# A change to a kernel

A Trainium2 kernel in raw Bass for eight cores. Each change is traced through the code before it is run; then its result is given, and at the end why.

## The inputs

From the reference program:

~~~python
kernel_name = 'mk_macaron_d1_jaxref_1024_81f2fd'
~~~

The reference program's inputs, by name, type and shape, before any split over the cores:

~~~text
L0_attn_hidden_states: float32 [8, 2048, 1024]
L0_attn_Wq: float32 [1024, 1024]
L0_attn_Wk: float32 [1024, 1024]
L0_attn_Wv: float32 [1024, 1024]
L0_attn_Wg1: float32 [128, 1024]
L0_attn_Wg2: float32 [1024, 128]
L0_attn_g_norm_weight: float32 [1024]
L0_attn_Wo: float32 [1024, 1024]
L0_ffn_q_w: float32 [1024, 1024]
L0_ffn_k_w: float32 [1024, 1024]
L0_ffn_v_w: float32 [64, 1024, 128]
L0_ffn_o_w: float32 [64, 128, 1024]
L0_ffn_sel_v_w: float32 [64, 1024]
L0_ffn_sel_o_w: float32 [64, 1024]
L0_ffn_route_scale: float32 [1]
~~~

## The kernel

This version passes the check below. Parts that the changes do not touch are left out, as marked.

~~~python
import contextlib
import numpy as np
import concourse.bass as bass
import concourse.mybir as mybir
from concourse.bass_utils import run_bass_kernel_spmd
F32 = mybir.dt.float32
BF16 = mybir.dt.bfloat16
AF = mybir.ActivationFunctionType
ALU = mybir.AluOpType
AX = mybir.AxisListType
T = 2048
D = 1024
H = 8
E = 8
NT = 16
ND = 8
VP = 130
# ... lines 18 to 23 left out
class Signal:
    def __init__(self, handle, step):
        self.handle = handle
        self.step = step
        self.n = 0
    def on(self, instruction):
        instruction.then_inc(self.handle, self.step)
        self.n += 1
        return self.n
class Engine:
# ... lines 34 to 36 left out
    def wait_ge(self, signal, count):
        if count > self.past.get(id(signal), 0):
            self.past[id(signal)] = count
            self.e.wait_ge(signal.handle, count * signal.step)
# ... lines 41 to 43 left out
COMPUTE_SIGNALS = (
    "cast",
# ... lines 46 to 52 stand in the diff
    "ke", "kcp", "ksc", "kcy", "klz", "kiz", "qm",
    "sc_ps", "ptm", "kt_ps", "ktt", "oc_ps", "st_ps", "spb", "gb", "og", "gnws",
# ... lines 55 to 57 left out
DMA_SIGNALS = ("ident_in", "const_in", "stg0", "stg1", "stg2", "stg3", "stg4", "stg5", "gsc0", "gsc1", "gbc", "y_out")
class Pieces:
# ... lines 60 to 62 left out
    def add(self, name, pieces):
        first = len(self.all)
# ... lines 65 to 69 left out
def head_slices(din_t, dst, dst0, h):
    out = []
    for g in range(2):
        v = din_t.ap().rearrange("p (c j) -> p c j", c=ND)
        out.append((v[:, g * 4:(g + 1) * 4, h * 128:(h + 1) * 128],
                    dst[:, dst0 + g * 512:dst0 + (g + 1) * 512].rearrange("p (c j) -> p c j", c=4)))
    return out
def columns(din_t, col0, ncols, dst, dst0):
    return [(din_t.ap()[:, col0 + i * 512:col0 + (i + 1) * 512],
             dst[:, dst0 + i * 512:dst0 + (i + 1) * 512]) for i in range(ncols // 512)]
NSL = H * 4
# ... lines 81 to 91 stand in the diff
    h, q4 = n // 4, n % 4
    if n == 0:
        placed = []
# ... lines 95 to 102 stand in the diff
    ahead, close = [], []
    if h + 1 < H:
        if n in (1, 2):
            ahead = [("v", 1, i, eg) for i in range(7 * n - 5, 7 * n + 2) for eg in range(2)]
        elif q4 < 3:
            ahead = [("v", h + 1, i, eg) for i in range((0, 5, 10)[q4], (5, 10, 16)[q4])
                     for eg in range(2)]
        else:
            ahead = [("k", h + 1, g) for g in range(4)] + [("q", h + 1, g) for g in range(3)]
            close = [("q", h + 1, 3)]
    out = [("o", n - 1, j) for j in range(8)] if n > 0 else []
    if not ahead:
        held = [("o", n - 2, j) for j in range(5, 8)] if n > NSL - 4 else []
        placed = list(zip((0, 2, 4), held)) + list(zip((6, 8, 10, 12, 14), out))
    else:
        lead = ahead[:{1: 12, 2: 9}.get(n, 6)]
        rest = ahead[len(lead):]
# ... lines 120 to 123 left out
        placed = [(k * 16 // len(groups), group) for k, group in enumerate(groups)]
    if n > 0:
# ... lines 126 to 131 stand in the diff
def final_groups():
    yield ("o", NSL - 2, 5)
# ... lines 134 to 167 stand in the diff
    nc = bass.Bass("TRN2", target_bir_lowering=False)
    din = {}
    def inp(name, shape, dtype=F32):
        din[name] = nc.dram_tensor(name, list(shape), dtype, kind="ExternalInput")
    inp("x", [128, NT * D])
    inp("wq_t", [128, ND * D]); inp("wk_t", [128, ND * D]); inp("wv_t", [128, ND * D])
    inp("wg1_t", [128, ND * 128]); inp("wg2_t", [128, D]); inp("wo_t", [128, ND * D])
# ... lines 175 to 187 left out
    with stk:
        X = sb("X", 128, NT * D, F32)
        XN = sb("XN", 128, ND * T, BF16)
        ARN = sb("ARN", 128, 16384, BF16)
# ... lines 192 to 195 left out
        QH = sb("QH", 128, T, BF16)
        KH = sb("KH", 128, T, BF16)
        VH = sb("VH", 128, NT * VP, BF16)
        U1 = sb("U1", 128, (T + NT * VP) // 2, F32)
        EXPT = sb("EXPT", 128, 1024, BF16)
        CTXH = sb("CTXH", 128, 1024, BF16)
        GTM = sb("GTM", 128, NT * 64, F32)
# ... lines 203 to 205 left out
        SC2 = sb("SC2", 128, 512, F32)
        LNS = sb("LNS", 128, 64, F32)
# ... lines 208 to 210 left out
        ONESF = sb("ONESF", 128, 1, F32)
        VACC = sb("VACC", 128, 256, F32)
        CTXN = sb("CTXN", 128, 512, BF16)
        ROUTE = sb("ROUTE", 128, 1, F32)
        GNW = sb("GNW", 128, ND, F32)
        PSP = psr("psp", 128, 2048, F32)
        PSB = [PSP[:, i * 512:(i + 1) * 512] for i in range(4)] + [
            psr("psb4", 128, 512, F32)[:, :], psr("psb5", 128, 512, F32)[:, :]]
        CTX = psr("ctx", 128, 1024, F32)
        PBB = [CTX[:, i * 512:(i + 1) * 512].bitcast(BF16) for i in range(2)]
        G1 = KH
        class S:
            pass
        S.x_in = [Signal(stk.enter_context(nc.semaphore(f"x_in{i}")), 16) for i in range(NT)]
        (S.cast, S.ln_var, S.ln_veps, S.ln_lg, S.ln_rstd, S.ln_half, S.ln_nmr, S.ln_xst, S.ln_tp,
# ... lines 226 to 232 stand in the diff
         S.ke, S.kcp, S.ksc, S.kcy, S.klz, S.kiz, S.qm,
         S.sc_ps, S.ptm, S.kt_ps, S.ktt, S.oc_ps, S.st_ps, S.spb, S.gb, S.og, S.gnws,
# ... lines 235 to 237 left out
        S.ident_in, S.const_in, S.stg0, S.stg1, S.stg2, S.stg3, S.stg4, S.stg5, S.gsc0, S.gsc1, S.gbc, S.y_out = (
            Signal(stk.enter_context(nc.semaphore(n)), 16) for n in DMA_SIGNALS)
        S.stg = (S.stg0, S.stg1, S.stg2, S.stg3, S.stg4, S.stg5)
        S.gsc = (S.gsc0, S.gsc1)
# ... lines 242 to 265 left out
        def slot_loads(f, n):
            h, q4 = n // 4, n % 4
# ... lines 268 to 306 left out
        for f in range(2):
            for name in early[f]:
                P.add(name, contents[name])
            for n in range(NSL):
                for name in slot_loads(f, n):
                    P.add(name, contents[name])
            if f == 0:
# ... lines 314 to 320 stand in the diff
            slot = p % 6 if p < FIRST else p % 2
            before = [k for k in range(max(0, p - 6), p) if STAGE[k] == slot]
            STAGE.append(slot)
            LANDED.append(LANDED[before[-1]] + 1 if before else 1)
            USED.append(before[-1] + 1 if before else 0)
        def FH(f, h):
            return f * H + h
        def FHQ(f, h, q4):
            return (f * H + h) * 4 + q4
# ... lines 330 to 345 left out
        RSTD = VACC[:, 48:64]
# ... lines 347 to 375 left out
        GSCR = ARN[:, 0:4096].bitcast(F32)
        OGP = U1[:, 1024:2048].rearrange("p (g e) -> p g e", e=8)
        OGS = GSCR[:, 1024:2048].rearrange("p (g e) -> p g e", e=8)
        OM1 = SC2[:, 192:320]
        OM2 = SC2[:, 320:448]
        def staged(p):
            k = STAGE[p]
# ... lines 383 to 390 stand in the diff
        CTXQ = CTX[:, :].rearrange("p (b c) -> p b c", b=4)
        def DSUM(n):
            return LNS[:, 48 + 4 * (n % 2):52 + 4 * (n % 2)]
        def RDEN(n):
            return LNS[:, 56 + 4 * (n % 2):60 + 4 * (n % 2)]
        def KHB(h):
            return KH[:, :] if h % 2 == 0 else UB[:, NT * VP:NT * VP + T]
# ... lines 398 to 407 left out
        def sp_program(e):
            sp = Engine(e)
# ... lines 410 to 413 left out
            for p in range(len(P.all)):
# ... lines 415 to 417 left out
                if p == FIRST:
                    for nm, dst in (("route", ROUTE), ("onesb", ONESB), ("onesf", ONESF), ("triu", TRIU),
                                    ("gnw", GNW)):
# ... lines 421 to 426 stand in the diff
                gp.wait_ge(S.stg[STAGE[p]], LANDED[p])
                S.cast.on(gp.e.tensor_copy(P.all[p][1], staged(p)))
# ... lines 429 to 431 left out
            def wait_free(name):
                kind = name[0] if isinstance(name, tuple) else name
                if kind == "fv0":
                    h = name[2] - 2
                    if h < 0:
                        gp.wait_ge(S.wo_ps, 32 * name[1])
                    elif h == 0:
                        gp.wait_ge(S.v_ps, (FH(name[1], 0) * NT + NT) * 2)
                    else:
                        gp.wait_ge(S.o_ps, FHQ(name[1], h - 1, 3) * 8 + 8)
                elif kind == "fo0" and name[2] == 0:
                    gp.wait_ge(S.wo_ps, 32 * name[1])
                elif kind == "fo0":
                    gp.wait_ge(S.v_ps, (FH(name[1], name[2]) * NT + NT) * 2)
                elif kind == "qk":
                    gp.wait_ge(S.qk_ps, FH(name[1], name[2]) * 8)
                elif kind == "wg1":
                    gp.wait_ge(S.qk_ps, H * 8)
                elif kind == "gw":
                    gp.wait_ge(S.v_ps, H * 32)
                elif kind == "wo0":
                    gp.wait_ge(S.o_ps, FHQ(0, 6, 3) * 8 + 8)
            def weighted_ones(f, h):
                if h == 0:
                    gp.wait_ge(S.ln_tp, 2 * f * NT + NT)
                else:
# ... lines 458 to 463 stand in the diff
                gp.wait_ge(S.o_eq, f + 1)
                n = S.o_mk.on(gp.e.tensor_scalar(OGS, OGS, 0.0, None, ALU.is_lt))
                gp.wait_ge(S.o_mk, n)
                S.o_mk.on(gp.e.tensor_tensor(OGS, OGS, OGP, ALU.mult))
            def output_gates(f):
                gp.wait_ge(S.o_m2, f + 1)
                S.o_ge.on(gp.e.tensor_tensor(OGS, OGP, spread8(OM2), ALU.subtract))
                gp.wait_ge(S.o_ge, f + 1)
                n = S.o_gp.on(gp.e.tensor_scalar(OGS, OGS, 0.0, None, ALU.is_ge))
                gp.wait_ge(S.o_gp, n)
                n = S.o_gp.on(gp.e.tensor_tensor(OGS, OGS, OGP, ALU.mult))
                gp.wait_ge(S.o_gp, n)
                gp.wait_ge(S.o_w, f * 4 + 4)
                S.ogate.on(gp.e.tensor_tensor(GOTM[:, :].rearrange("p (g e) -> p g e", e=8), OGS,
                                              spread8(OM1), ALU.mult))
            for f in range(2):
                if f == 1:
                    gp.wait_ge(S.vp_ps, NU * 2)
                    cast(("fv0", 1, 0))
                    cast(("fv1", 1, 0))
                    gp.wait_ge(S.gp_ps, NU * 2)
                    cast(("qk", 1, 0))
                    gp.wait_ge(S.oc_ps, NU * 2)
                    gp.wait_ge(S.spb, NU * 4)
# ... lines 488 to 491 left out
                for n in range(NSL):
                    names = slot_loads(f, n)
                    pieces = [p for name in names for p in range(*P.groups[name])]
                    starts = {P.groups[name][0]: name for name in names}
# ... lines 496 to 503 stand in the diff
                        for k, p in enumerate(pieces):
                            if (2 + k * 14 // len(pieces) if n > 1 else k * 16 // len(pieces)) == t2:
# ... lines 506 to 508 left out
                if f == 0:
                    cast("wo1")
                    for idx in range(4, 12):
                        hp, kind = (idx - 4) // 3, (idx - 4) % 3
                        gp.wait_ge((S.kp_ps, S.qp_ps, S.vp_ps)[kind], (hp * 4 + 4) * 2)
                        cast(("gw", idx))
        def pe_program(e):
            pe = Engine(e)
# ... lines 517 to 525 stand in the diff
                pe.wait_ge(S.ident_in, 1)
                pe.wait_ge(S.ln_xst, ln * NT + i + 1)
                pe.wait_bank(freed, b)
                for dc in range(ND):
                    last = pe.e.transpose(norm_bank(ln, i)[:, dc * 128:(dc + 1) * 128],
                                          LNT(ln, i)[:, dc * 128:(dc + 1) * 128], IDT[:, :])
# ... lines 532 to 538 stand in the diff
                for tl in range(4):
                    i = 4 * g + tl
                    for dc in range(ND):
                        last = mm(PSB[b][:, tl * 128:(tl + 1) * 128],
                                  XN[:, dc * T + i * 128:dc * T + (i + 1) * 128],
                                  FSEL[:, dc * 128:(dc + 1) * 128], dc == 0, dc == ND - 1)
# ... lines 545 to 551 stand in the diff
                for dc in range(ND):
                    last = mm(PSB[b], QKW[:, wi * 1024 + dc * 128:wi * 1024 + (dc + 1) * 128],
                              XN[:, dc * T + g * 512:dc * T + (g + 1) * 512], dc == 0, dc == ND - 1)
# ... lines 555 to 561 stand in the diff
                for dc in range(ND):
                    last = mm(PSB[b], XN[:, dc * T + i * 128:dc * T + (i + 1) * 128],
                              w[:, dc * 1024 + eg * 512:dc * 1024 + (eg + 1) * 512], dc == 0, dc == ND - 1)
# ... lines 565 to 571 stand in the diff
                    i = 4 * g + tl
                    last = pe.e.transpose(PSB[b].bitcast(BF16)[0:64, tl * 128:(tl + 1) * 128],
                                          GOTM[:, i * 64:(i + 1) * 64], IDT[:, :])
# ... lines 575 to 581 stand in the diff
                    c = slice(tl * 128, (tl + 1) * 128)
                    last = pe.e.transpose(PSB[b].bitcast(BF16)[:, c], CTXN[:, c], IDT[:, :])
# ... lines 584 to 590 stand in the diff
                pe.wait_ge(S.cast, P.last(("fo1", f, n // 4)))
                pe.wait_bank(freed, b)
                for x in range(E):
                    last = mm(PSB[b], GCTX[:, x * 512 + tl * 128:x * 512 + (tl + 1) * 128],
                              w[:, x * 1024 + dh * 512:x * 1024 + (dh + 1) * 512], x == 0, x == E - 1)
                S.o_ps.on(last)
                freed[b] = (S.o_ev, SL(f, n) * 8 + j + 1)
            def group(f, g):
                if g[0] == "sel":
                    select_gates(f, g[1])
                elif g[0] in ("q", "k"):
                    head_group(f, "qk".index(g[0]), g[1], g[2])
                elif g[0] == "v":
                    expert_group(f, g[1], g[2], g[3])
                elif g[0] == "gt":
                    gate_transposes(f, g[1])
                elif g[0] == "ctx":
                    context_transposes(f, g[1])
                elif g[0] == "o":
                    output_group(f, g[1], g[2])
                elif g[0] == "ln" and g[1][0] == "t" and f == 0:
                    norm_tile(1, int(g[1][1:]))
            def scores(f, r):
                n, t2 = r // NT, r % NT
                h, q4 = n // 4, n % 4
                if h == 0:
                    pe.wait_ge(S.qk0_ev, QK0(f, 1, t2 // 4) + 1)
                    pe.wait_ge(S.qk0_ev, QK0(f, 0, q4) + 1)
                else:
                    pe.wait_ge(S.qk_ev, QKN(f, h, 1, t2 // 4) + 1)
                    pe.wait_ge(S.qk_ev, QKN(f, h, 0, q4) + 1)
# ... lines 622 to 625 left out
            def context(f, r):
                n, t2 = r // NT, r % NT
                h = n // 4
                pe.wait_ge(S.es, f * NSL * NT + r + 1)
                pe.wait_ge(S.vh, FH(f, h) * NT + t2 + 1)
# ... lines 631 to 634 left out
                for b in range(4):
                    last = mm(CTXQ[:, b, 0:129], ES(r)[:, b * 128:(b + 1) * 128],
                              VHB(h)[:, t2 * VP:t2 * VP + 129], t2 == 0 and b % 2 == 0, t2 == NT - 1)
# ... lines 638 to 651 stand in the diff
                for n in range(NSL):
                    placed = slot_groups(n)
                    for t2 in range(NT):
                        r = n * NT + t2
                        if r + 2 < NSL * NT:
# ... lines 657 to 664 left out
            def key_group(u, z):
                hp, q4 = u // 4, u % 4
                pe.wait_ge(S.cast, P.last(("gw", hp * 3)))
                pe.wait_ge(S.ln_xn, NT + 4 * q4 + 4)
# ... lines 669 to 675 left out
            def query_group(u, z):
                hp, q4 = u // 4, u % 4
# ... lines 678 to 685 left out
            def value_group(u, g):
                hp, q4 = u // 4, u % 4
# ... lines 688 to 690 left out
                for tl in range(2):
                    t0 = q4 * 512 + (2 * g + tl) * 128
# ... lines 693 to 697 left out
            def gate_group(u, z):
                hp, q4 = u // 4, u % 4
                h = 2 * hp + z
                pe.wait_ge(S.cast, P.last("wg2"))
                pe.wait_ge(S.g1_ev, q4 + 1)
# ... lines 703 to 723 left out
            def chunk(u, j):
                first = u % 4 == 0 and j == 0
# ... lines 726 to 767 left out
            def output_tile(i):
                if i == 4:
                    squares(NU - 1)
                for dh in range(2):
                    output_job(i, dh)
# ... lines 773 to 800 left out
            def gla():
                for u in range(NU):
# ... lines 803 to 820 left out
                    if more:
                        for g in range(2):
# ... lines 823 to 829 stand in the diff
            ffn(1)
        def act_program(e):
            act = Engine(e)
            def normalize_tile(ln, i):
                act.wait_ge(S.ln_nmr, ln * 4 + i // 4 + 1)
                act.wait_ge(S.ln_tp, ln * NT + max(0, i - (2 if ln == 1 else 3)))
                S.ln_xst.on(act.e.activation(LNT(ln, i), X[:, i * D:(i + 1) * D],
                                             AF.Identity, bias=NMR[:, i:i + 1],
                                             scale=RSTD[:, i:i + 1]))
            def deviation(ln, g):
                rstd = RSTD[:, 4 * g:4 * g + 4]
                act.wait_ge(S.ln_veps, ln * 4 + g + 1)
                S.ln_lg.on(act.e.activation(rstd, rstd, AF.Ln))
# ... lines 843 to 858 stand in the diff
                S.sig.on(act.e.activation(logits, logits, AF.Sigmoid))
            def evict_context(f, n):
                act.wait_ge(S.ctx_ps, SL(f, n) + 1)
                act.wait_ge(S.ct_ps, SL(f, n))
                S.cs.on(act.e.copy(CTXN[:, :].rearrange("p (b c) -> p b c", b=4), CTXQ[:, :, 0:128]))
                act.wait_ge(S.rden, SL(f, n) - 1)
# ... lines 865 to 870 left out
            def spread_gates(f, n):
                h, q4 = n // 4, n % 4
                act.wait_ge(S.gsc[q4 % 2], f * 2 + q4 // 2 + 1)
                act.wait_ge(S.gctx, SL(f, n) * 4)
                act.wait_ge(S.cast, FIRST)
# ... lines 876 to 896 stand in the diff
                        act.wait_ge(S.s_ps, r + 1)
                        S.es.on(act.e.activation(ES(r), BS[r % 2], AF.Exp, scale=SCALE_FFN))
                        if t2 == 1 and n > 0:
                            evict_context(f, n - 1)
                        if n == 0 and t2 in (12, 13):
                            store_gates(f, t2 - 12)
                        if n == 1 and t2 in (1, 2):
# ... lines 904 to 914 stand in the diff
                act.wait_ge(S.kcp, UZ(u - 1, z) + 1)
                act.wait_ge(S.ksc, UZ(u - 1, z) + 1)
                S.ke.on(act.e.activation(KF(z), BA[z], AF.Exp))
# ... lines 918 to 945 left out
            def inverse(q4):
                act.wait_ge(S.iv, q4 + 1)
                S.ivl.on(act.e.activation(INV[:, q4 * 4:(q4 + 1) * 4], INV[:, q4 * 4:(q4 + 1) * 4], AF.Ln))
                act.wait_ge(S.ivl, q4 + 1)
# ... lines 950 to 973 left out
            S.ident_in.on(act.e.dma_start(IDT[:, :], din["ident"].ap()))
            for i in range(1, NT, 2):
                S.x_in[i].on(act.e.dma_start(X[:, i * D:(i + 1) * D], din["x"].ap()[:, i * D:(i + 1) * D]))
            ffn(0)
# ... lines 978 to 988 stand in the diff
            def statistics(ln, i):
                if ln == 0:
                    dve.wait_ge(S.x_in[i], 1)
                elif ln == 1:
                    dve.wait_ge(S.o_ev, FHQ(0, H - 1, i // 4) * 8 + (i % 4) * 2 + 2)
# ... lines 994 to 1012 left out
            def place_tile(ln, i):
                dve.wait_ge(S.ln_tp, ln * NT + i + 1)
                dst = XN.ap().rearrange("p (c t) -> p c t", c=ND)[:, :, i * 128:(i + 1) * 128]
# ... lines 1016 to 1028 left out
            def layernorm(ln):
                for step in NORM_ORDER[ln]:
# ... lines 1031 to 1037 stand in the diff
                dve.wait_ge(S.o_m2, n)
                dve.wait_ge(S.o_w, S.o_w.on(v.tensor_tensor(OM1, OM1, OM2, ALU.add)))
# ... lines 1040 to 1052 stand in the diff
                    v.tensor_tensor(mk, p, m13.to_broadcast([128, 64, 8]), ALU.is_equal)))
                dve.wait_ge(S.g_mk, S.g_mk.on(
                    v.scalar_tensor_tensor(mk, mk, NEG_BIG, p, ALU.mult, ALU.add)))
                dve.wait_ge(S.g_m2, S.g_m2.on(v.reduce_max(m23, mk, AX.X)))
                dve.wait_ge(S.g_f, S.g_f.on(v.tensor_tensor(w, m1, m2, ALU.add)))
                dve.wait_ge(S.g_ge, S.g_ge.on(
                    v.tensor_tensor(ge, p, m23.to_broadcast([128, 64, 8]), ALU.is_ge)))
                dve.wait_ge(S.g_f, S.g_f.on(v.tensor_scalar(w, w, 1e-9, None, ALU.max)))
                n = S.g_gp.on(v.tensor_tensor(ge, ge, p, ALU.mult))
                dve.wait_ge(S.g_f, S.g_f.on(v.reciprocal(w, w)))
# ... lines 1063 to 1081 stand in the diff
                dve.wait_ge(S.vh, FH(f, h) * NT + i)
                dve.wait_ge(S.vgate, f * 2 + i // 8 + 1)
                for step in range(4):
# ... lines 1085 to 1091 stand in the diff
                        else:
                            dve.wait_ge(S.vacc, n + 2 * step + eg - 1)
# ... lines 1094 to 1107 stand in the diff
                    S.gctx.on(v.tensor_tensor(
                        GCTX.rearrange("p (x t) -> p x t", x=E)[:, :, c],
                        ctx[:, c].rearrange("p (o t) -> p o t", o=1).to_broadcast([128, E, 128]),
                        GBC.rearrange("p (x t) -> p x t", x=E)[:, :, c], ALU.mult))
            def out_add(f, n, j):
                ti, dh = (n % 4) * 4 + j // 2, j % 2
# ... lines 1114 to 1124 stand in the diff
                    value_tile(f, g[1], g[2])
# ... lines 1126 to 1139 stand in the diff
                    for _, g in slot_groups(n):
                        group(f, g)
                if f == 1:
                    for g in final_groups():
                        group(f, g)
# ... lines 1145 to 1164 left out
            def sum_squares(u):
                hp, q4 = u // 4, u % 4
# ... lines 1167 to 1191 left out
            def handover():
                S.gnws.on(v.tensor_scalar(GNWS, GNW[:, :], SCALE_GLA, None, ALU.mult))
                for step in HAND_DVE:
                    kind, k = step[0], int(step[1:] or 0)
                    if kind == "o":
                        out_add(0, NSL - 2, k)
# ... lines 1198 to 1204 stand in the diff
                        scan(0, k)
                    elif kind == "q":
# ... lines 1207 to 1251 left out
        with nc.Block() as blk:
            @blk.tensor
            def _(t):
                pe_program(t)
            @blk.vector
            def _(v):
                dve_program(v)
            @blk.scalar
            def _(s):
                act_program(s)
            @blk.gpsimd
            def _(g):
                pool_program(g)
            @blk.sync
            def _(s):
                sp_program(s)
    return nc
def _prep_host(inputs):
# ... lines 1270 to 1301 left out
    sel = np.concatenate([sv, so], axis=0).T
# ... lines 1303 to 1318 left out
~~~

## The check

Each version is built for the chip and then run in the instruction-level simulator with its race detector on. The run must end, and the outputs must be finite and agree with the reference within bounds. A version can fail by a data race, a semaphore race, a deadlock, NaN or inf, wrong values, a read of memory that it has not written, or a refusal by the build. The simulator fills memory that was never written with NaN and refuses most reads of bytes that still belong to an earlier tile. The race detector takes semaphore waits and drains, with what follows from them, as order. Queue order serves between TensorE's matmuls and transposes, except in the row-tile case below; on another engine it does not order a compute instruction's write after an earlier compute instruction's read, whatever the distance. It also counts as data races, when nothing orders them, two engines on one PSUM bank and 32-partition quadrant, reads included; two matmuls from different row tiles of one tiling mode into one bank and quadrant; and two Pool instructions in which different Q7 cores both read or both write the same 16 partitions, the cores being counted from each operand's start partition. A wait on an engine's compute instruction covers its earlier compute instructions. Most reads of SBUF or PSUM bytes last written under another tensor's name are refused, padding included.

## Change 1, to the kernel above

~~~diff
--- before.py
+++ after.py
@@ -46,7 +46,7 @@
     "ln_var", "ln_veps", "ln_lg", "ln_rstd", "ln_half", "ln_nmr", "ln_xst", "ln_tp", "ln_xn",
     "sel_ps", "sel_ev", "sig", "g_m1", "g_eq1", "g_mk", "g_m2", "g_f", "g_ge", "g_gp",
     "o_m1", "o_eq", "o_mk", "o_m2", "o_w", "o_ge", "o_gp",
-    "vgate", "ogate",
+    "v_eq", "v_mk", "v_w", "v_ge", "v_gp", "vgate", "ogate",
     "gt_ps", "gt_ev", "qk_ps", "qk_ev", "qk0_ev", "v_ps", "vacc", "vh", "s_ps", "es", "ctx_ps",
     "vone", "cs", "dcol", "rden", "ct_ps", "gctx", "o_ps", "o_ev",
     "g1_ps", "g1_ev", "kp_ps", "qp_ps", "vp_ps", "gp_ps", "pq_ev", "vev",
@@ -81,11 +81,21 @@
 LAST_HEAD = NSL - 4
 def prologue_groups(g):
     return [("sel", g), ("k", 0, g), ("q", 0, g)]
+def start_groups(f):
+    if f == 1:
+        return [g for k in range(4) for g in prologue_groups(k)]
+    names = {"S": "sel", "k": "k", "q": "q"}
+    return [(names[s[0]],) + ((0,) if s[0] != "S" else ()) + (int(s[1:]),)
+            for s in START_PE if s[0] in names]
 def lead_groups():
     return [("v", 0, i, eg) for i in range(2) for eg in range(2)]
+START_PE = ("t0 w t1 w t2 w t3 w w w w w t4 S0 t5 w t6 w t7 w w w w S1 t8 t9 t10 t11 k0 q0 k1 q1 t12 S2 t13 k2 "
+            "t14 q2 t15 S3 k3 q3").split()
+START_ACT = ("d0 n0 n1 n2 n3 d1 n4 n5 S0 n6 n7 d2 n8 n9 S1 n10 n11 K0 Q0 d3 K1 n12 n13 Q1 n14 S2 n15 g0 K2 Q2 "
+             "S3 g1 K3 Q3").split()
 NORM_AHEAD = {
-    NSL - 2: ((7, "s0"), (9, "s1"), (11, "s2"), (13, "s3"), (15, "v0")),
-    NSL - 1: ((3, "h0"), (5, "s4"), (7, "s5"), (8, "t0"), (9, "p0"), (9, "s6"), (10, "t1"), (11, "p1"),
+    NSL - 2: ((5, "s0"), (6, "s1"), (8, "s2"), (10, "s3"), (11, "v0")),
+    NSL - 1: ((0, "h0"), (5, "s4"), (7, "s5"), (8, "t0"), (9, "p0"), (9, "s6"), (10, "t1"), (11, "p1"),
               (11, "s7"), (12, "t2"), (12, "v1"), (13, "p2"), (14, "t3"), (15, "p3")),
 }
 def slot_groups(n):
@@ -95,8 +105,8 @@
         for t2 in range(NT):
             h0, i = (0, t2 + 2) if t2 + 2 < NT else (1, t2 + 2 - NT)
             placed += [(t2, ("v", h0, i, 0)), (t2, ("v", h0, i, 1))]
-            if t2 in (0, 1, 4):
-                placed.append((t2, ("gate", ("om1", "v", "om2")[t2 // 2 + t2 % 2])))
+            if t2 in (0, 2, 4):
+                placed.append((t2, ("gate", ("first", "value", "output")[t2 // 2])))
             if t2 in (9, 10, 13, 14):
                 placed.append((t2, ("gt", (9, 10, 13, 14).index(t2))))
         return placed
@@ -126,6 +136,8 @@
         early = [p for p in placed if p[0] < 1]
         late = [p for p in placed if p[0] >= 1]
         placed = early + [(1, ("ctx", n - 1))] + late
+        if not ahead:
+            placed.append((4, ("ctl", n - 1)))
     for at, step in NORM_AHEAD.get(n, ()):
         placed.append((at, ("ln", step)))
     return sorted(placed, key=lambda p: p[0])
@@ -134,34 +146,35 @@
     yield ("ctx", NSL - 1)
     for j in range(6, 8):
         yield ("o", NSL - 2, j)
+    yield ("ctl", NSL - 1)
     for j in range(8):
         yield ("o", NSL - 1, j)
-def bank_numbers():
+def bank_numbers(f):
     banks = {}
     narrow = 0
-    for group in ([g for k in range(4) for g in prologue_groups(k)] + lead_groups()
+    for group in (start_groups(f) + lead_groups()
                   + [g for n in range(LAST_HEAD) for _, g in slot_groups(n)]):
-        if group[0] != "gate":
+        if group[0] not in ("gate", "ctl"):
             banks[group] = len(banks) % 4
     for group in [g for n in range(LAST_HEAD, NSL) for _, g in slot_groups(n)] + list(final_groups()):
         if group[0] == "ctx":
             banks[group] = 4 if group[1] == NSL - 1 else 2
         elif group[0] == "o" and group[1] == NSL - 1:
             banks[group] = 2 + group[2] % 2
-        elif group[0] != "ln":
+        elif group[0] not in ("ln", "ctl"):
             banks[group] = narrow % 2
             narrow += 1
     return banks
 NU = 16
 NORM_ORDER = {
-    0: ("s0 s1 s2 s3 v0 s4 h0 s5 p0 s6 p1 s7 v1 p2 p3 h1 s8 p4 s9 s10 p5 s11 v2 p6 p7 h2 s12 p8 s13 p9 "
-        "s14 s15 v3 p10 p11 h3 p12 p13 p14 p15").split(),
-    2: ("a4 s0 a5 s1 a6 s2 a7 s3 v0 s4 h0 a8 s5 p0 a9 s6 p1 a10 s7 v1 p2 a11 h1 s8 p3 a12 s9 p4 a13 s10 p5 "
-        "a14 s11 v2 p6 a15 h2 s12 p7 s13 p8 s14 p9 s15 v3 p10 h3 p11 p12 p13 p14 p15").split(),
+    0: ("s0 s1 s2 s3 v0 s4 h0 s5 p0 s6 p1 s7 v1 p2 p3 h1 s8 s9 p4 p5 s10 p6 s11 v2 p7 h2 s12 s13 p8 s14 p9 "
+        "s15 v3 p10 h3 p11 p12 p13 p14 p15").split(),
+    2: ("s0 a4 s1 s2 a5 s3 v0 a6 h0 s4 a7 s5 a8 p0 s6 a9 p1 s7 v1 a10 p2 h1 a11 p3 s8 s9 a12 p4 s10 a13 p5 "
+        "s11 v2 a14 p6 h2 a15 p7 s12 s13 p8 s14 p9 s15 v3 p10 h3 p11 p12 p13 p14 p15").split(),
 }
 HAND_PE = ("o5 c o6 o7 O0 g0 O1 k0 O2 k1 O3 t4 O4 q0 t5 O5 q1 t6 O6 t7 O7 t8 v0 t9 v1 t10 g1 t11 g2 "
            "t12 t13 t14 t15 g3").split()
-HAND_DVE = ("h1 o5 c o6 o7 s8 O0 g0 s9 O1 s10 O2 s11 v2 O3 k0 p4 O4 s12 k1 p5 O5 h2 s13 p6 O6 s14 p7 O7 "
+HAND_DVE = ("h1 o5 c o6 o7 d s8 O0 g0 s9 O1 s10 O2 s11 v2 O3 k0 p4 O4 s12 k1 p5 O5 h2 s13 p6 O6 s14 p7 O7 "
             "s15 v3 p8 h3 p9 p10 e0 g1 p11 e1 q0 q1 g2 p12 p13 p14 p15 g3").split()
 HAND_ACT = ("n4 n5 n6 k0 k1 n7 l0 l1 i0 i1 d2 n8 n9 n10 d3 n11 n12 q n13 n14 n15").split()
 def build_program():
@@ -226,7 +239,7 @@
          S.ln_xn,
          S.sel_ps, S.sel_ev, S.sig, S.g_m1, S.g_eq1, S.g_mk, S.g_m2, S.g_f, S.g_ge, S.g_gp,
          S.o_m1, S.o_eq, S.o_mk, S.o_m2, S.o_w, S.o_ge, S.o_gp,
-         S.vgate, S.ogate,
+         S.v_eq, S.v_mk, S.v_w, S.v_ge, S.v_gp, S.vgate, S.ogate,
          S.gt_ps, S.gt_ev, S.qk_ps, S.qk_ev, S.qk0_ev, S.v_ps, S.vacc, S.vh, S.s_ps, S.es, S.ctx_ps,
          S.vone, S.cs, S.dcol, S.rden, S.ct_ps, S.gctx, S.o_ps, S.o_ev,
          S.g1_ps, S.g1_ev, S.kp_ps, S.qp_ps, S.vp_ps, S.gp_ps, S.pq_ev, S.vev,
@@ -314,7 +327,7 @@
                 P.add("wo1", contents["wo1"])
                 for idx in range(4, 12):
                     P.add(("gw", idx), contents["gw", idx])
-        BANK = bank_numbers()
+        BANK = (bank_numbers(0), bank_numbers(1))
         FIRST = P.last(early[0][-1])
         STAGE, LANDED, USED = [], [], []
         for p in range(len(P.all)):
@@ -383,8 +396,12 @@
             if k < 2:
                 return STG[:, k * 512:(k + 1) * 512]
             return ARN[:, 4096:8192].bitcast(F32)[:, (k - 2) * 512:(k - 1) * 512]
+        VM = [SC2[:, j * 64:(j + 1) * 64] for j in range(3)]
+        VGP = U1[:, 512:1024].rearrange("p (g e) -> p g e", e=8)
+        VGM = GSCR[:, 0:512].rearrange("p (g e) -> p g e", e=8)
+        VGE = GSCR[:, 512:1024].rearrange("p (g e) -> p g e", e=8)
         def spread8(m):
-            return m.rearrange("p (g o) -> p g o", o=1).to_broadcast([128, 128, 8])
+            return m.rearrange("p (g o) -> p g o", o=1).to_broadcast([128, m.shape[1], 8])
         GCTX = ARN[:, 0:4096]
         GBC = ARN[:, 4096:8192]
         BS = PSB[4:6]
@@ -421,6 +438,14 @@
                         S.const_in.on(sp.e.dma_start(dst[:, :], din[nm].ap()))
                 sp.wait_ge(S.cast, USED[p])
                 S.stg[STAGE[p]].on(sp.e.dma_start(staged(p), P.all[p][0]))
+            for i in range(NT - 1):
+                sp.wait_ge(S.o_ev, FHQ(1, H - 1, i // 4) * 8 + (i % 4) * 2 + 2)
+                S.y_out.on(sp.e.dma_start(y.ap()[:, i * D:(i + 1) * D], X[:, i * D:(i + 1) * D]))
+            for dh in range(2):
+                half = slice((NT - 1) * D + dh * 512, (NT - 1) * D + (dh + 1) * 512)
+                sp.wait_ge(S.o_ev, FHQ(1, H - 1, 3) * 8 + 7 + dh)
+                S.y_out.on(sp.e.dma_start(y.ap()[:, half], X[:, half]))
+            sp.wait_ge(S.y_out, NT + 1)
         def pool_program(e):
             gp = Engine(e)
             def cast_piece(p):
@@ -458,6 +483,25 @@
                     gp.wait_ge(S.vgate, f * 2 + 2)
                     gp.wait_ge(S.ogate, f + 1)
                 S.vone.on(gp.e.memset(VHB(h)[:, 0:NT * VP].rearrange("p (i c) -> p i c", i=NT)[:, :, 128:129], 2.0))
+            def mask_values(f):
+                gp.wait_ge(S.g_m1, f * 2 + 2)
+                gp.wait_ge(S.vgate, f * 2 + 1)
+                S.v_eq.on(gp.e.tensor_tensor(VGM, VGP, spread8(VM[0]), ALU.subtract))
+                gp.wait_ge(S.v_eq, f + 1)
+                n = S.v_mk.on(gp.e.tensor_scalar(VGM, VGM, 0.0, None, ALU.is_lt))
+                gp.wait_ge(S.v_mk, n)
+                S.v_mk.on(gp.e.tensor_tensor(VGM, VGM, VGP, ALU.mult))
+            def later_value_gates(f):
+                gp.wait_ge(S.g_m2, f * 2 + 2)
+                S.v_ge.on(gp.e.tensor_tensor(VGE, VGP, spread8(VM[1]), ALU.subtract))
+                gp.wait_ge(S.v_ge, f + 1)
+                n = S.v_gp.on(gp.e.tensor_scalar(VGE, VGE, 0.0, None, ALU.is_ge))
+                gp.wait_ge(S.v_gp, n)
+                n = S.v_gp.on(gp.e.tensor_tensor(VGE, VGE, VGP, ALU.mult))
+                gp.wait_ge(S.v_gp, n)
+                gp.wait_ge(S.v_w, f * 4 + 4)
+                S.vgate.on(gp.e.tensor_tensor(GTM[:, 512:1024].rearrange("p (g e) -> p g e", e=8), VGE,
+                                              spread8(VM[2]), ALU.mult))
             def mask_largest(f):
                 gp.wait_ge(S.o_m1, f + 1)
                 S.o_eq.on(gp.e.tensor_tensor(OGS, OGP, spread8(OM1), ALU.subtract))
@@ -496,8 +540,10 @@
                     for t2 in range(NT):
                         if n == 0 and t2 == 0:
                             weighted_ones(f, 0)
-                        if n == 0 and t2 == 2:
+                        if n == 0 and t2 == 1:
+                            mask_values(f)
                             mask_largest(f)
+                            later_value_gates(f)
                         if n == 0 and t2 == 6:
                             output_gates(f)
                             weighted_ones(f, 1)
@@ -517,9 +563,8 @@
             freed = {}
             def mm(out, lhsT, rhs, start, stop):
                 return pe.e.matmul(out, lhsT, rhs, start=start, stop=stop, skip_group_check=True)
-            def warm_up():
-                pe.wait_ge(S.ident_in, 1)
-                for _ in range(180):
+            def warm(times):
+                for _ in range(times):
                     mm(PSB[5][:, 0:128], IDT[:, :], IDT[:, :], True, True)
             def norm_tile(ln, i):
                 b = NB(ln, i)
@@ -532,7 +577,7 @@
                 S.ln_tp.on(last)
                 freed[b] = (S.ln_xn, ln * NT + i + 1)
             def select_gates(f, g):
-                b = BANK["sel", g]
+                b = BANK[f]["sel", g]
                 pe.wait_ge(S.cast, P.last(("fsel", f)))
                 pe.wait_ge(S.ln_xn, 2 * f * NT + 4 * g + 4)
                 pe.wait_bank(freed, b)
@@ -545,7 +590,7 @@
                 S.sel_ps.on(last)
                 freed[b] = (S.sel_ev, f * 4 + g + 1)
             def head_group(f, wi, h, g):
-                b = BANK["qk"[wi], h, g]
+                b = BANK[f]["qk"[wi], h, g]
                 pe.wait_ge(S.cast, P.last(("qk", f, h)))
                 pe.wait_ge(S.ln_xn, 2 * f * NT + 4 * g + 4)
                 pe.wait_bank(freed, b)
@@ -555,7 +600,7 @@
                 S.qk_ps.on(last)
                 freed[b] = (S.qk0_ev, QK0(f, wi, g) + 1) if h == 0 else (S.qk_ev, QKN(f, h, wi, g) + 1)
             def expert_group(f, h, i, eg):
-                b = BANK["v", h, i, eg]
+                b = BANK[f]["v", h, i, eg]
                 w = value_weights(f, h)
                 pe.wait_ge(S.cast, P.last((("fv0", "fv1")[eg], f, h)))
                 pe.wait_bank(freed, b)
@@ -565,7 +610,7 @@
                 S.v_ps.on(last)
                 freed[b] = (S.vacc, (FH(f, h) * NT + i) * 8 + 7 + eg)
             def gate_transposes(f, g):
-                b = BANK["gt", g]
+                b = BANK[f]["gt", g]
                 pe.wait_ge(S.ogate, f + 1)
                 pe.wait_bank(freed, b)
                 for tl in range(4):
@@ -575,7 +620,7 @@
                 S.gt_ps.on(last)
                 freed[b] = (S.gt_ev, f * 4 + g + 1)
             def context_transposes(f, n):
-                b = BANK["ctx", n]
+                b = BANK[f]["ctx", n]
                 pe.wait_ge(S.cs, SL(f, n) + 1)
                 pe.wait_bank(freed, b)
                 for tl in range(4):
@@ -584,7 +629,7 @@
                 S.ct_ps.on(last)
                 freed[b] = (S.gctx, SL(f, n) * 4 + 4)
             def output_group(f, n, j):
-                b = BANK["o", n, j]
+                b = BANK[f]["o", n, j]
                 tl, dh = j // 2, j % 2
                 w = output_weights(f, n // 4)
                 pe.wait_ge(S.gctx, SL(f, n) * 4 + tl + 1)
@@ -638,14 +683,30 @@
                 if t2 == NT - 1:
                     S.ctx_ps.on(last)
                     freed[("t", 0)] = freed[("t", 1)] = (S.dcol, SL(f, n) + 1)
+            def start():
+                for step in START_PE:
+                    kind, k = step[0], int(step[1:] or 0)
+                    if kind == "t":
+                        norm_tile(0, k)
+                    elif kind == "S":
+                        select_gates(0, k)
+                    elif kind == "w":
+                        warm(8)
+                    else:
+                        head_group(0, "qk".index(kind), 0, k)
             def ffn(f):
-                for i in range(NT):
-                    if f == 1 and i < 8:
-                        output_tile(i + 8)
-                    norm_tile(2 * f, i)
-                    if i >= 4 and i % 4 < 3:
-                        group(f, prologue_groups(i // 4 - 1)[i % 4])
-                for g in prologue_groups(3) + lead_groups():
+                if f == 0:
+                    start()
+                else:
+                    for i in range(NT):
+                        if i < 8:
+                            output_tile(i + 8)
+                        norm_tile(2, i)
+                        if i >= 4 and i % 4 > 0:
+                            group(1, prologue_groups(i // 4 - 1)[i % 4 - 1])
+                    for g in prologue_groups(3):
+                        group(1, g)
+                for g in lead_groups():
                     group(f, g)
                 scores(f, 0)
                 scores(f, 1)
@@ -823,7 +884,8 @@
                             value_group(u + 1, g)
                 for i in range(8):
                     output_tile(i)
-            warm_up()
+            pe.wait_ge(S.ident_in, 1)
+            warm(220)
             ffn(0)
             handover()
             gla()
@@ -843,16 +905,20 @@
                 act.wait_ge(S.ln_lg, ln * 4 + g + 1)
                 S.ln_rstd.on(act.e.activation(rstd, rstd, AF.Exp, scale=-0.5))
                 act.wait_ge(S.ln_rstd, ln * 4 + g + 1)
-            def evict_group(f, g):
+            def evict_selection(f, g):
                 act.wait_ge(S.sel_ps, f * 4 + g + 1)
                 S.sel_ev.on(act.e.copy(
                     U1[:, 0:2048].rearrange("p (s x) -> p s x", s=2)[:, :, g * 256:(g + 1) * 256].rearrange(
                         "p s (t c) -> p t s c", t=4),
-                    PSB[BANK["sel", g]].rearrange("p (t s c) -> p t s c", t=4, s=2)))
+                    PSB[BANK[f]["sel", g]].rearrange("p (t s c) -> p t s c", t=4, s=2)))
+            def evict_first_head(f, wi, g):
+                act.wait_ge(S.qk_ps, f * H * 8 + 2 * g + 2 - wi)
+                S.qk0_ev.on(act.e.copy((QH, KH)[wi][:, g * 512:(g + 1) * 512],
+                                       PSB[BANK[f]["qk"[wi], 0, g]]))
+            def evict_group(f, g):
+                evict_selection(f, g)
                 for wi in (1, 0):
-                    act.wait_ge(S.qk_ps, f * H * 8 + 2 * g + 2 - wi)
-                    S.qk0_ev.on(act.e.copy((QH, KH)[wi][:, g * 512:(g + 1) * 512],
-                                           PSB[BANK["qk"[wi], 0, g]]))
+                    evict_first_head(f, wi, g)
             def sigmoid(f, k):
                 act.wait_ge(S.sel_ev, f * 4 + 2 * k + 2)
                 logits = U1[:, 0:2048].rearrange("p (s x) -> p s x", s=2)[:, :, k * 512:(k + 1) * 512]
@@ -876,21 +942,38 @@
                 row = (f * 4 + q4) * 64 + h * 8
                 run = gsc.ap()[row:row + 8, :].rearrange("x t -> (x t)")
                 S.gbc.on(act.e.dma_start(GBC, run.partition_broadcast(128)))
+            def start():
+                for step in START_ACT:
+                    kind, k = step[0], int(step[1:])
+                    if kind == "d":
+                        deviation(0, k)
+                    elif kind == "n":
+                        normalize_tile(0, k)
+                    elif kind == "S":
+                        evict_selection(0, k)
+                    elif kind == "g":
+                        sigmoid(0, k)
+                    else:
+                        evict_first_head(0, "QK".index(kind), k)
             def ffn(f):
-                for g in range(4):
-                    deviation(2 * f, g)
-                    normalize_tile(2 * f, 4 * g)
-                    normalize_tile(2 * f, 4 * g + 1)
-                    if g == 3 or (f, g) == (0, 2):
-                        evict_group(f, g - 2)
-                    normalize_tile(2 * f, 4 * g + 2)
-                    normalize_tile(2 * f, 4 * g + 3)
-                    if (f, g) == (1, 1):
-                        evict_group(f, 0)
-                sigmoid(f, 0)
-                evict_group(f, 2)
-                evict_group(f, 3)
-                sigmoid(f, 1)
+                if f == 0:
+                    start()
+                else:
+                    for g in range(4):
+                        deviation(2, g)
+                        normalize_tile(2, 4 * g)
+                        normalize_tile(2, 4 * g + 1)
+                        if g > 1:
+                            evict_group(1, g - 2)
+                        normalize_tile(2, 4 * g + 2)
+                        normalize_tile(2, 4 * g + 3)
+                    sigmoid(1, 0)
+                    evict_group(1, 2)
+                    evict_selection(1, 3)
+                    sigmoid(1, 1)
+                    for wi in (1, 0):
+                        evict_first_head(1, wi, 3)
+                act.e.activation(LNS[:, 0:1], RSTD[:, 0:1], AF.Exp)
                 for n in range(NSL):
                     for t2 in range(NT):
                         r = SL(f, n) * NT + t2
@@ -904,11 +987,13 @@
                             store_gates(f, t2 + 1)
                         if t2 == (8 if n else 14):
                             spread_gates(f, n)
+                        if f == 0 and n == NSL - 2 and t2 == 13:
+                            deviation(1, 0)
                         if f == 0 and n == NSL - 1:
-                            if t2 in (2, 14):
-                                deviation(1, t2 // 14)
-                            if t2 in (5, 7, 9, 12):
-                                normalize_tile(1, (5, 7, 9, 12).index(t2))
+                            if t2 == 14:
+                                deviation(1, 1)
+                            if t2 in (3, 5, 7, 9):
+                                normalize_tile(1, (3, 5, 7, 9).index(t2))
                 evict_context(f, NSL - 1)
             def key_exponential(u, z):
                 act.wait_ge(S.kp_ps, UZ(u, z) + 1)
@@ -978,11 +1063,6 @@
             handover()
             gla()
             ffn(1)
-            for i in range(NT):
-                q4, tl = i // 4, i % 4
-                act.wait_ge(S.o_ev, FHQ(1, H - 1, q4) * 8 + tl * 2 + 2)
-                S.y_out.on(act.e.dma_start(y.ap()[:, i * D:(i + 1) * D], X[:, i * D:(i + 1) * D]))
-            act.wait_ge(S.y_out, NT)
         def dve_program(e):
             dve = Engine(e)
             v = dve.e
@@ -1031,7 +1111,16 @@
                     norm_step(ln, step)
             def largest(f):
                 dve.wait_ge(S.sig, f * 2 + 2)
+                S.g_m1.on(v.reduce_max(VM[0].rearrange("p (g o) -> p g o", o=1), VGP, AX.X))
                 S.o_m1.on(v.reduce_max(OM1.rearrange("p (g o) -> p g o", o=1), OGP, AX.X))
+            def value_weight(f):
+                m1, m2, w = VM
+                dve.wait_ge(S.v_mk, f * 2 + 2)
+                dve.wait_ge(S.g_m2, S.g_m2.on(v.reduce_max(m2.rearrange("p (g o) -> p g o", o=1), VGM, AX.X)))
+                dve.wait_ge(S.v_w, S.v_w.on(v.tensor_tensor(w, m1, m2, ALU.add)))
+                dve.wait_ge(S.v_w, S.v_w.on(v.tensor_scalar(w, w, 1e-9, None, ALU.max)))
+                dve.wait_ge(S.v_w, S.v_w.on(v.reciprocal(w, w)))
+                S.v_w.on(v.tensor_tensor(w, w, ROUTE[:, 0:1].to_broadcast([128, 64]), ALU.mult))
             def output_weight(f):
                 dve.wait_ge(S.o_mk, f * 2 + 2)
                 n = S.o_m2.on(v.reduce_max(OM2.rearrange("p (g o) -> p g o", o=1), OGS, AX.X))
@@ -1040,13 +1129,13 @@
                 dve.wait_ge(S.o_w, S.o_w.on(v.tensor_scalar(OM1, OM1, 1e-9, None, ALU.max)))
                 dve.wait_ge(S.o_w, S.o_w.on(v.reciprocal(OM1, OM1)))
                 S.o_w.on(v.tensor_tensor(OM1, OM1, ROUTE[:, 0:1].to_broadcast([128, 128]), ALU.mult))
-            def value_gates(f, k):
-                dve.wait_ge(S.sig, f * 2 + k + 1)
-                if f == 0 and k == 0:
+            def value_gates(f):
+                dve.wait_ge(S.sig, f * 2 + 1)
+                if f == 0:
                     dve.wait_ge(S.const_in, 5)
                 p, mk, ge = (b[:, :].rearrange("p (g e) -> p g e", e=8) for b in (
-                    U1[:, k * 512:(k + 1) * 512], GSCR[:, 0:512], GSCR[:, 512:1024]))
-                m1, m2, w = (SC2[:, j * 64:(j + 1) * 64] for j in range(3))
+                    U1[:, 0:512], GSCR[:, 0:512], GSCR[:, 512:1024]))
+                m1, m2, w = VM
                 m13, m23, w3 = (m.rearrange("p (g o) -> p g o", o=1) for m in (m1, m2, w))
                 dve.wait_ge(S.g_m1, S.g_m1.on(v.reduce_max(m13, p, AX.X)))
                 dve.wait_ge(S.g_eq1, S.g_eq1.on(
@@ -1063,19 +1152,19 @@
                 dve.wait_ge(S.g_f, S.g_f.on(
                     v.tensor_tensor(w, w, ROUTE[:, 0:1].to_broadcast([128, 64]), ALU.mult)))
                 dve.wait_ge(S.g_gp, n)
-                S.vgate.on(v.tensor_tensor(GTM[:, k * 512:(k + 1) * 512].rearrange("p (g e) -> p g e", e=8), ge,
+                S.vgate.on(v.tensor_tensor(GTM[:, 0:512].rearrange("p (g e) -> p g e", e=8), ge,
                                         w3.to_broadcast([128, 64, 8]), ALU.mult))
             def evict_gates(f, g):
                 dve.wait_ge(S.gt_ps, f * 4 + g + 1)
                 dve.wait_ge(S.gsc[g % 2], f * 2 + g // 2)
                 S.gt_ev.on(v.tensor_copy(GFMH[0:64, (g % 2) * 512:(g % 2 + 1) * 512],
-                                         PSB[BANK["gt", g]].bitcast(BF16)[0:64, 0:512]))
+                                         PSB[BANK[f]["gt", g]].bitcast(BF16)[0:64, 0:512]))
             def evict_head(f, wi, h, g):
                 dve.wait_ge(S.qk_ps, FH(f, h) * 8 + (1 - wi) * 4 + g + 1)
                 dst = QH[:, :] if wi == 0 else KHB(h)
                 if wi == 0:
                     dve.wait_ge(S.s_ps, (SL(f, (h - 1) * 4 + g) + 1) * NT)
-                S.qk_ev.on(v.tensor_copy(dst[:, g * 512:(g + 1) * 512], PSB[BANK["qk"[wi], h, g]]))
+                S.qk_ev.on(v.tensor_copy(dst[:, g * 512:(g + 1) * 512], PSB[BANK[f]["qk"[wi], h, g]]))
             def value_tile(f, h, i):
                 n = (FH(f, h) * NT + i) * 8
                 vacc = (VACC[:, 0:128], VACC[:, 128:256])
@@ -1085,7 +1174,7 @@
                     for eg in range(2):
                         x = eg * 4 + step
                         dve.wait_ge(S.v_ps, (FH(f, h) * NT + i) * 2 + eg + 1)
-                        part = PSB[BANK["v", h, i, eg]][:, step * 128:(step + 1) * 128]
+                        part = PSB[BANK[f]["v", h, i, eg]][:, step * 128:(step + 1) * 128]
                         gcol = GTM[:, i * 64 + h * 8 + x:i * 64 + h * 8 + x + 1]
                         if step == 0:
                             S.vacc.on(v.tensor_scalar(vacc[eg], part, gcol, None, ALU.mult))
@@ -1094,14 +1183,15 @@
                             S.vacc.on(v.scalar_tensor_tensor(vacc[eg], part, gcol, vacc[eg], ALU.mult, ALU.add))
                 dve.wait_ge(S.vacc, n + 8)
                 S.vh.on(v.tensor_tensor(VHB(h)[:, i * VP:i * VP + 128], vacc[0], vacc[1], ALU.add))
-            def gated_context(f, n):
+            def gated_context(f, n, quarters):
                 m = SL(f, n)
-                dve.wait_ge(S.dcol, m + 1)
-                S.rden.on(v.reciprocal(RDEN(n), DSUM(n)))
+                if 0 in quarters:
+                    dve.wait_ge(S.dcol, m + 1)
+                    S.rden.on(v.reciprocal(RDEN(n), DSUM(n)))
                 dve.wait_ge(S.ct_ps, m + 1)
                 dve.wait_ge(S.gbc, m + 1)
-                ctx = PSB[BANK["ctx", n]].bitcast(BF16)
-                for tl in range(4):
+                ctx = PSB[BANK[f]["ctx", n]].bitcast(BF16)
+                for tl in quarters:
                     c = slice(tl * 128, (tl + 1) * 128)
                     if m > 0:
                         dve.wait_ge(S.o_ps, (m - 1) * 8 + 2 * tl + 2)
@@ -1114,11 +1204,11 @@
                 dve.wait_ge(S.rden, SL(f, n) + 1)
                 dve.wait_ge(S.o_ps, SL(f, n) * 8 + j + 1)
                 x = X[:, ti * D + dh * 512:ti * D + (dh + 1) * 512]
-                S.o_ev.on(v.scalar_tensor_tensor(x, PSB[BANK["o", n, j]], RDEN(n)[:, j // 2:j // 2 + 1], x,
+                S.o_ev.on(v.scalar_tensor_tensor(x, PSB[BANK[f]["o", n, j]], RDEN(n)[:, j // 2:j // 2 + 1], x,
                                                ALU.mult, ALU.add))
             def group(f, g):
                 if g[0] == "gate":
-                    {"om1": largest, "om2": output_weight, "v": lambda f: value_gates(f, 1)}[g[1]](f)
+                    {"first": largest, "value": value_weight, "output": output_weight}[g[1]](f)
                 elif g[0] in ("q", "k"):
                     evict_head(f, "qk".index(g[0]), g[1], g[2])
                 elif g[0] == "v" and g[3] == 1:
@@ -1126,14 +1216,16 @@
                 elif g[0] == "gt":
                     evict_gates(f, g[1])
                 elif g[0] == "ctx":
-                    gated_context(f, g[1])
+                    gated_context(f, g[1], range(3 if g[1] >= LAST_HEAD - 1 else 4))
+                elif g[0] == "ctl":
+                    gated_context(f, g[1], range(3, 4))
                 elif g[0] == "o":
                     out_add(f, g[1], g[2])
                 elif g[0] == "ln" and f == 0:
                     norm_step(1, g[1])
             def ffn(f):
                 layernorm(2 * f)
-                value_gates(f, 0)
+                value_gates(f)
                 for g in lead_groups():
                     group(f, g)
                 for n in range(NSL):
@@ -1198,7 +1290,9 @@
                     elif kind == "O":
                         out_add(0, NSL - 1, k)
                     elif kind == "c":
-                        gated_context(0, NSL - 1)
+                        gated_context(0, NSL - 1, range(3))
+                    elif kind == "d":
+                        gated_context(0, NSL - 1, range(3, 4))
                     elif kind == "g":
                         evict_low_rank(k)
                     elif kind == "k":
~~~

### Trace

1. Hunks in order.
- Signals: `v_eq v_mk v_w v_ge v_gp` are added.
- `start_groups`, `START_PE`, `START_ACT`: a new phase 0 start order on PE and ACT. `NORM_AHEAD` moves earlier.
- `slot_groups`: gates become first/value/output at t2 0, 2, 4; a `ctl` group is added at 4 when nothing is ahead.
- `bank_numbers(f)`: banks per phase; `ctl` takes no bank.
- `NORM_ORDER`, `HAND_DVE`: reordered, with step `d` added.
- `VM` (SC2[:,0:192]), `VGP`, `VGM`, `VGE`: new views. `spread8` takes its width from its argument.
- SP: issues the output DMAs, 15 whole tiles and 2 halves.
- Pool: `mask_values`, `later_value_gates` for the second half of the value gates.
- PE: `warm`, `start`, and a changed f=1 prologue.
- ACT: split evictions, `start`, a bare `activation(LNS[:, 0:1], RSTD[:, 0:1], AF.Exp)` before the slots, moved deviations, y DMAs removed.
- DVE: `largest` also reduces VGP; `value_weight` is added; `gated_context` takes quarters.

2. Gate counts. Do the new waits match?
- `g_m1` rises once in `value_gates` and once in `largest`, so 2 per phase, matching `f * 2 + 2`. `g_m2` does the same.
- `v_mk` rises twice per phase. `v_w` rises four times (add, max, reciprocal, mult), matching `f * 4 + 4`.
- `vgate` rises once on DVE, then once on Pool, which has waited for `f * 2 + 1`.
- The f=0 values are g_m1 2, v_mk 2, v_w 4, vgate 2; the f=1 values are twice these.

3. Do Pool and DVE block each other in slot 0?
- DVE at t2=0 places v tile 2, then "first"; Pool at t2=1 masks and then waits for `g_m2` 2. DVE's "value" at t2=2 waits only for v_mk 2, which Pool issued before that wait.
- "output" at t2=4 needs o_mk 2, from `mask_largest`, which also precedes the wait. Tile 8 arrives at t2=6, the first to need vgate 2.
- No cycle appears.

4. Gate buffers.
- `largest` rewrites VM[0]. Its earlier readers are the `is_equal` compare and the add into w; `value_gates` waits for the signals of those (g_eq1, g_f) on DVE itself.
- The last reader of VM[2] is the vgate multiply; `value_weight` writes w only after v_mk, which Pool raised after vgate `f * 2 + 1`.
- VGM and VGE reuse GSCR; Pool's same vgate wait orders them after `value_gates`. Pool's operands are all SBUF. Ordered.

5. Start order, PE against ACT.
- ACT S0 comes after n5 and needs sel_ps 1; PE's S0 comes after t4 and needs ln_xn 4. DVE's p3 precedes s8 and needs only t3.
- ACT S1 after n9 needs PE's S1 after t7, and DVE's p7 follows t7 only. ACT d3 needs v3, which precedes p10.
- S2 needs ln_xn 12; p11 needs t11 and h3, both before PE's S2. S3 needs p15, after t15 and n15.
- K and Q evictions use qk_ps 2g+2−wi: K0 at 1, Q0 at 2, Q3 at 8, the PE order. No block is visible; `NB` is left out.

6. Phase banks, counted for the next question. The f=0 groups are S0, S1, k0, q0, k1, q1, S2, k2, q2, S3, k3, q3, on banks 0,1,2,3,0,1,2,3,0,1,2,3. The lead groups follow: v(0,0,0) on bank 0, v(0,0,1) on 1, v(0,1,0) on 2, v(0,1,1) on 3. Their freeing events are the evictions of q2, S3, k3 and q3.

7. The bare activation: who else touches its operands?
- `RSTD = VACC[:, 48:64]`, so it reads VACC column 48.
- `value_tile` has `vacc = (VACC[:, 0:128], VACC[:, 128:256])` and at step 0 writes `vacc[0]`, covering column 48.
- On ACT the activation follows K3 and Q3, and it raises no semaphore.

8. Is DVE's first `vacc[0]` write ordered after that read?
- Its waits in `value_tile(0,0,0)`: `S.vh` ≥ 0 (nothing), `S.vgate` ≥ 1, `S.v_ps` ≥ 1.
- vgate 1 comes from DVE itself, after sig 1, which is ACT's g0, long before Q3.
- v_ps 1 comes from PE's v(0,0,0). That group waits for the fv0 cast and for bank 0. Bank 0 was freed by `(S.qk0_ev, QK0(f, wi, g) + 1)` for q2, so ACT is known only to have finished Q2.
- Remaining on ACT after Q2: S3, g1, K3, Q3, then the activation. Nothing on the path to DVE's write waits for any of these.

9. Might another route close it?
- DVE's `layernorm` ends with p15, waiting for ln_tp 16; that covers n15, the last true reader of RSTD, but ACT runs n15 before K2.
- PE's `scores(f, 0)`, which does wait on all needed K and Q evictions, comes after the lead groups.
- The fv0 cast waits on DMA landings, not on ACT.
- Even v(0,1,1), which waits for Q3's eviction, would not cover an instruction issued after Q3. The first ACT increment after the activation is `S.es`, and the writes of lead tiles 0 and 1 do not wait on es.
- The Trainium skill's architecture page says the engines run in parallel and synchronise only through semaphores; so the ACT read and the DVE write are unordered.

10. Phase 1. ACT ends K3, Q3, then the activation; the lead group on bank 0 is freed by q2 (index 8 in S0 k0 q0 … order). The same pair is unordered again.

11. Its output, LNS[:,0:1]. Layer-norm statistics for this phase lie behind ln_nmr; DSUM starts at column 48 and RDEN at column 56. The exact low-column layout is left out, so no finding is placed there.

12. Split context. n=28 has no `ahead`, so ctx 27 does quarters 0–2 and `ctl` 27 does quarter 3 at t2=4, before o(27,6). In slot 31 quarter 3 of context 30 needs o(29,7), placed at t2=4 ahead of `ctl` by stable sort. Each context therefore gives four gctx increments.

13. Output DMAs. SP waits for the o_ev value of both halves for tiles 0–14, and for 7+dh at the last tile. There are 15+2=17 DMAs, matching `NT + 1`; the removed ACT waits are replaced.

14. Weighing. Values would stay right, since the activation's result appears to be only a table preload. But the ACT read of VACC column 48 and the DVE write of VACC[:,0:128] have no ordering path in either phase, on any schedule. No deadlock or count fault was found ahead of it. The forecast is a data race, met first at the start of phase 0's lead value tiles.

Verdict before the run: it fails with a data race (chance of passing: 7 in 100).

### Result

The version failed with a data race.

~~~text
RaceCondition: Single-core race (core 0)
WRITE(VACC) without proper synchronization with prior op READ(VACC) which is Activation instruction #48, but this WRITE is only synchronized with Activation instructions through #43.
Prior Instruction I-29150 : ACT Activation out=[dt.float32@LNS_set:[[64, 128], [1, 1]]] in=[dt.float32@VACC_set+48:[[256, 128], [1, 1]], 0, 1, 0] func=ActivationFunctionType.Exp 
Current Instruction I-21131 : DVE TensorScalarPtr out=[dt.float32@VACC_set:[[256, 128], [1, 128]]] in=[dt.float32@psp_set:[[2048, 128], [1, 128]], dt.float32@GTM_set:[[1024, 128], [1, 1]]] op0=AluOpType.mult reverse0=False op1=AluOpType.bypass reverse1=False apply_transpose=False is_tensor_scalar_addr=False is_scalar_tensor_tensor=False is_tensor_tensor_scan=False negate_second_output=False  update:S[vacc]++1
~~~

## Trying a fix

Steps 7 and 8 found it. The READ is VACC column 48 (`RSTD[:, 0:1]`), Activation #48; the WRITE to columns 0 to 127 is synchronized only through #43. A repair must give the preload an input that nobody rewrites: `IDT` serves, with `ident_in` awaited, in both phases.

~~~diff
--- before.py
+++ after.py
@@ -974,5 +974,6 @@
                     for wi in (1, 0):
                         evict_first_head(1, wi, 3)
-                act.e.activation(LNS[:, 0:1], RSTD[:, 0:1], AF.Exp)
+                act.wait_ge(S.ident_in, 1)
+                act.e.activation(LNS[:, 0:1], IDT[:, 0:1], AF.Exp)
                 for n in range(NSL):
                     for t2 in range(NT):
~~~

The preload no longer touches VACC, so the lead value tiles have nothing of it to wait for. IDT holds finite values loaded by one DMA, and PE already waits for that same count, so the new wait cannot block. The output stays LNS column 0; its last phase users likely lie behind `ln_nmr`, and DVE's next writes there follow `es`. The moved layer norm steps and the left-out buffer maps could still hide a second race. Chance of passing: 80 in 100.

The patched version deadlocked.

~~~text
DeadlockException: Deadlock detected!
simulate(): machine quiescent with 5 timeline(s) still parked — deadlock:
  Core 0: PE waits for ACT, ACT waits for DVE, DVE waits for PE.
  Core 0: PE is stuck at I-12062 (EventSemaphore, just before kernel.py:565): sel_ev (Sem127) is 4 and must be >= 5. ACT I-31006 (TensorCopy, kernel.py:910) would add 1, but comes 6 instructions after I-31000, where ACT is stuck; 3 more instructions would add to it.
  Core 0: ACT is stuck at I-31000 (EventSemaphore, just before kernel.py:898): ln_nmr (Sem122) is 10 and must be >= 11. DVE I-25579 (TensorScalarPtr, kernel.py:1093) would add 1, but comes 7 instructions after I-25572, where DVE is stuck; 1 more instruction would add to it.
[cut]
~~~

### A second try, on top of the first

The race is gone; the run reached phase 1 and met a deadlock that the race hid. PE waits for `sel_ev` 5, the eviction of `S0`, before a matmul. ACT sits at `ln_nmr` 11, DVE's `h2`, before tile 8, while DVE waits for PE; DVE's detail is cut. Transpose 8 needs ACT's tile 8, so PE is earlier, after `S0` at i = 5: likely in `output_tile(14)`, its bank left out. DVE's order has `a14` before `h2`, ACT's `evict_group(1, 0)` follows tile 9: a cycle. The change moved that eviction from after tile 7. Only `S0` must leave there. `K0` and `Q0` should stay after tile 9, because PE's `q0` now follows `output_tile(15)` and `a15` now follows `h2`, so an earlier wait for `q0` might close another cycle.

~~~diff
--- before.py
+++ after.py
@@ -964,8 +964,13 @@
                         normalize_tile(2, 4 * g)
                         normalize_tile(2, 4 * g + 1)
-                        if g > 1:
-                            evict_group(1, g - 2)
+                        if g == 2:
+                            for wi in (1, 0):
+                                evict_first_head(1, wi, 0)
+                        if g == 3:
+                            evict_group(1, 1)
                         normalize_tile(2, 4 * g + 2)
                         normalize_tile(2, 4 * g + 3)
+                        if g == 1:
+                            evict_selection(1, 0)
                     sigmoid(1, 0)
                     evict_group(1, 2)
~~~

After tile 7 ACT waits only for PE's S0, which needs p3 and transpose 5, both reachable before h2. Its eviction frees the bank, then a14, p6 and h2 follow, and ACT passes tiles 8 and 9 before it waits for k0 and q0. Each group is still evicted once, in the same order, so sel_ev and qk0_ev keep their meaning. Left-out GLA banks and phase 1 buffers remain the risk. Chance of passing: 82 in 100.

The patched version passed the check.

The run confirms both patches together; it was not run on a chip. The preload no longer reads VACC, and `S0` is evicted after tile 7, so the patch cures both faults and keeps the rest of the change. It gives up only deferring that one eviction past tile 9. An input that nobody rewrites is not the only repair, as the first try has it: a signal on the preload that DVE awaited before its first `vacc[0]` write in each phase would also order the pair. The placement of `K0` and `Q0` was not tested alone, and naming `output_tile(14)` rests partly on bank lines left out and on DVE's report, which is cut.

## Why change 1 failed

The check's rule decides the race: semaphore waits and drains, with what follows from them, are order. The architecture page agrees that engines synchronize only through semaphores. Before the change ACT's printed RSTD reads ended with tile 15, ahead of the last evictions.

The second fault has its own rule: each engine runs its stream in order, so a wait must not stand ahead of the work that its own release depends on. Before the change, group 0 was evicted after tile 7, ahead of the wait for `h2`.

On a chip the race is real, but the result written to LNS column 0 has no printed consumer, so damage to the outputs is unclear (not run). The deadlock would hold there too, for its waits are in the program.

The trace in hindsight. The forecast of a data race was right, and steps 7 to 9 decided it; step 8's list of what follows Q2, with the activation as fifth, agrees with the report. The trace missed the second fault: step 5 checked the start order for phase 0 only, and step 14 found no deadlock. Its sentence that values would stay right was false for the change as written, since the run cannot end past the deadlock in phase 1. Step 1 listed the changed f=1 prologue, but no step walked PE, ACT and DVE through it. Step 10's phase 1 race was not shown separately, since the first run stopped at the first report. The patched version passed, so the remaining order ran to the end.

To carry over. When a dummy instruction is added to preload an activation table, check the buffer that its operand aliases, and whether any later writer on another engine waits for something issued at or after it. When a change reorders several engines' streams, walk the waits of each phase separately: an eviction moved past a wait can close a cycle in one phase only.
